# A change to a kernel

A Trainium2 kernel in raw Bass. Each change is traced through the code before it is run; then its result is given, and at the end why.

## The inputs

From the reference program:

~~~python
kernel_name = 'mk_xattn_ffn_d1_seqx_r2_c2380f'
_drawn_inputs = setup_inputs
def setup_inputs(seed: int=0):
    np.random.seed(seed)
    _w = jnp.asarray
    def _rec_inputs():
        import jax
        import jax.numpy as jnp
        _rk = jax.random.key(seed)
        x = -0.0003929 + 0.9999 * jax.random.normal(jax.random.fold_in(_rk, 1), (8, 512, 2048), jnp.float32)
        _lenS = 512 - jax.random.randint(jax.random.fold_in(_rk, 7), (8,), 0, max(1, 512 // 4) + 1, jnp.int32)
        _lenS2 = 512 - jax.random.randint(jax.random.fold_in(_rk, 8), (8,), 0, max(1, 512 // 4) + 1, jnp.int32)
        _ctx_4096P = jax.random.normal(jax.random.fold_in(_rk, 11), (8, 16, 2048), jnp.float32)
        _ctx_4096c = jax.random.dirichlet(jax.random.fold_in(_rk, 511), 0.3 * jnp.ones((16,), jnp.float32), (8, 512))
        _ctx_4096t = jnp.einsum('bsk,bkd->bsd', _ctx_4096c, _ctx_4096P)
        _ctx_4096t = _ctx_4096t * jax.lax.rsqrt(jnp.mean(jnp.square(_ctx_4096t)) + 1e-12) * 0.953939
        ctx_4096 = 2.81802e-05 + 1.00001 * (_ctx_4096t + 0.3 * jax.random.normal(jax.random.fold_in(_rk, 611), (8, 512, 2048), jnp.float32))
        return (x, ctx_4096)
    x, ctx_4096 = _rec_inputs()
    def _L0_xattn_setup():
        import jax, jax.numpy as jnp
        import numpy as np
        EMB_DIM = 256
        HEADS = 8
        key = jax.random.key(seed)
        kq, kk, kv = jax.random.split(key, 3)
        B, C, N = (8, EMB_DIM, 2048)
        q = jax.random.normal(kq, (B, C, N), dtype=jnp.float32)
        k = jax.random.normal(kk, (B, C, N), dtype=jnp.float32)
        v = jax.random.normal(kv, (B, C, N), dtype=jnp.float32)
        return {'q': q, 'k': k, 'v': v}
    _L0_xattn_all = _L0_xattn_setup()
    _L0_xattn_in = {k: v for k, v in _L0_xattn_all.items() if k in ()}
    del _L0_xattn_all
    def _L0_ffn_setup():
        import jax, jax.numpy as jnp
        import numpy as np
        LORA_SCALE = 16.0 / jnp.sqrt(16.0)
        TOP_K = 2
        key = jax.random.key(seed)
        k1, k2, k3, k4 = jax.random.split(key, 4)
        B_, S, D, O, E, R = (4, 1024, 2048, 2048, 4, 16)
        x = jax.random.normal(k1, (B_, S, D), dtype=jnp.float32)
        router_w = jax.random.normal(k2, (E, D), dtype=jnp.float32) * 0.02
        A = jax.random.normal(k3, (E, R, D), dtype=jnp.float32) * 0.02
        B = jax.random.normal(k4, (O,), dtype=jnp.float32)
        B = jax.random.normal(k4, (E, O, R), dtype=jnp.float32) * 0.02
        return {'x': x, 'router_w': router_w, 'A': A, 'B': B}
    _L0_ffn_all = _L0_ffn_setup()
    _L0_ffn_in = {k: v for k, v in _L0_ffn_all.items() if k in ('router_w', 'A', 'B')}
    del _L0_ffn_all
    return {'x': x, 'ctx_4096': ctx_4096, 'L0_ffn_router_w': _L0_ffn_in['router_w'], 'L0_ffn_A': _L0_ffn_in['A'], 'L0_ffn_B': _L0_ffn_in['B']}
def setup_inputs(seed=0):
    import zlib
    import numpy as np
    out = dict(_drawn_inputs(seed))
    spreads = {}
    factors = {}
    for name, (base, spread) in spreads.items():
        noise = np.random.default_rng([zlib.crc32(name.encode()), seed]).standard_normal(out[name].shape)
        drawn = base * np.exp(spread * noise) if base else spread * noise
        out[name] = jnp.asarray(drawn.astype(out[name].dtype))
    for name, factor in factors.items():
        out[name] = (out[name] * factor).astype(out[name].dtype)
    return out
~~~

## The kernel

This version passes the check below.

~~~python
from contextlib import ExitStack
import concourse.bass as bass
from concourse import mybir
P = 128
ALU = mybir.AluOpType
ACT = mybir.ActivationFunctionType
AX = mybir.AxisListType
F32 = mybir.dt.float32
F32R = mybir.dt.float32r
BF16 = mybir.dt.bfloat16
EPS = 1e-5
LORA_SCALE = 4.0
G = 4
CH = 4
NCH = G * CH
DH = 64
E = 4
R = 16
ER = E * R
NQ = ER + E + 1
COL_SUM = ER + E
COL_SQ = 72
COL_BEATS = 74
COL_RANK = COL_BEATS + 2 * E * E
COL_GREC = COL_RANK + E
COL_GSCALE = COL_GREC + 2
COL_MID = COL_GSCALE + 2
VW = P + 2
C_IDENT = 0
C_ONES = P
C_ORDER = 2 * P
C_HALF = 2 * P + 2 * E * E
C_WIDTH = C_HALF + 2
def after(eng, sem, value):
    if value > 0:
        eng.wait_ge(sem, value)
def xattn_lora_moe_kernel(nc, x, xt, ctxt, wt, bt, consts, out):
    N = x.shape[-1]
    NT = x.shape[0] * x.shape[1] // P
    NP = NT // 2
    W = N // G
    H2 = N // 2
    assert W == CH * P and N == NCH * P and P == 2 * DH and NT % 2 == 0
    x_rows = x.rearrange("b c n -> (b c) n")
    FIRST = -8
    LAST = 4 * (NT - 1) + 29
    with ExitStack() as stack:
        def sb(name, shape, dt=F32):
            return stack.enter_context(nc.sbuf_tensor(name, shape, dt))
        def bank(name, shape=(P, 512)):
            return stack.enter_context(nc.psum_tensor(name, list(shape), F32))
        def sem(name):
            return stack.enter_context(nc.semaphore(name))
        ctx_sb = sb("ctx_sb", [P, 4, NCH // 2, VW, 2])
        ek_sb = sb("ek_sb", [P, 2, NCH, P])
        x_sb = sb("x_sb", [P, 4, N])
        y_sb = sb("y_sb", [P, 8, NCH, P])
        attnT = sb("attnT", [P, 4, W])
        sq_a = sb("sq_a", [P, 2, H2])
        sq_b = sb("sq_b", [P, H2])
        sq_sum = sb("sq_sum", [P, 2, P])
        junk = sb("junk", [P, N], BF16)
        max_n = sb("max_n", [P, 2, P])
        kmax = sb("kmax", [P, 2])
        kmax_row = sb("kmax_row", [P, 2, P])
        kv_sb = sb("kv_sb", [P, 2, 2 * (DH + 1)])
        rden = sb("rden", [P, 2, CH])
        rz = sb("rz", [P, 2])
        bn_parts = sb("bn_parts", [P, 4, G, 6])
        bn_out = sb("bn_out", [P, 4, 2])
        x_sum = sb("x_sum", [P, 4])
        negmean1 = sb("negmean1", [P, 4])
        x_sq = sb("x_sq", [P, 4])
        var1e = sb("var1e", [P, 4])
        rstd1 = sb("rstd1", [P, 4])
        nbias1 = sb("nbias1", [P, 4])
        negmean2 = sb("negmean2", [P, 2])
        ex2 = sb("ex2", [P, 2])
        mean_sq = sb("mean_sq", [P, 2])
        var2e = sb("var2e", [P, 2])
        rstd2 = sb("rstd2", [P, 2])
        logits = sb("logits", [P, 2, E])
        lmax = sb("lmax", [P, 2])
        below_max = sb("below_max", [P, 2, E])
        beats_m = sb("beats_m", [P, 2, E, 2 * E])
        gexp = sb("gexp", [P, 2, E])
        gsel = sb("gsel", [P, 2, E])
        gsum = sb("gsum", [P, 2])
        gates = sb("gates", [P, 2, E])
        mid = sb("mid", [P, 2, 2 * ER])
        midT = sb("midT", [P, 2, 2 * P], F32R)
        cst = sb("cst", [P, C_WIDTH])
        w_sb = sb("w_sb", [P, NCH, NQ])
        w_mean = sb("w_mean", [P, ER + E])
        b_hi = sb("b_hi", [P, N], F32R)
        b_lo = sb("b_lo", [P, N], F32R)
        ident = cst[:, C_IDENT:C_IDENT + P]
        ones = cst[:, C_ONES:C_ONES + P]
        order_mask = cst[:, C_ORDER:C_ORDER + 2 * E * E]
        minus_half = cst[:, C_HALF:C_HALF + 1]
        b_rows = sq_a[:].rearrange("p h n -> p (h n)")
        kv_ps = [bank("kv_ps0"), bank("kv_ps1")]
        raw_ps = [bank("raw_ps0", (P, 2, 256)), bank("raw_ps1", (P, 2, 256))]
        num_ps = bank("num_ps", (P, 2, 512))
        delta_ps = [bank("delta_ps0"), bank("delta_ps1")]
        max_ps = num_ps[:, 0, 3 * P:4 * P]
        ctx_landed = [sem(f"ctx_landed{i}") for i in range(4)]
        x_landed = [sem(f"x_landed{i}") for i in range(4)]
        y_landed = [sem(f"y_landed{i}") for i in range(8)]
        out_stored = [sem(f"out_stored{i}") for i in range(8)]
        last_stored = sem("last_stored")
        cst_landed = sem("cst_landed")
        w_landed = sem("w_landed")
        b_landed = sem("b_landed")
        maxT_done = sem("maxT_done")
        kmaxT_done = sem("kmaxT_done")
        kv_done = sem("kv_done")
        num_done = sem("num_done")
        raw_done = sem("raw_done")
        sq_done = sem("sq_done")
        sq_folded = sem("sq_folded")
        sq_summed = sem("sq_summed")
        midT_done = sem("midT_done")
        delta_done = sem("delta_done")
        w_summed = sem("w_summed")
        tables_loaded = sem("tables_loaded")
        row_made = sem("row_made")
        x_summed = sem("x_summed")
        x_squared = sem("x_squared")
        ek_made = sem("ek_made")
        q_made = sem("q_made")
        sq_made = sem("sq_made")
        kv_copied = sem("kv_copied")
        gexp_made = sem("gexp_made")
        hi_made = sem("hi_made")
        w_mean_made = sem("w_mean_made")
        b_hi_made = sem("b_hi_made")
        max_made = sem("max_made")
        kmax_made = sem("kmax_made")
        bn_parts_made = sem("bn_parts_made")
        bn_made = sem("bn_made")
        negmean1_made = sem("negmean1_made")
        var1e_made = sem("var1e_made")
        nbias1_made = sem("nbias1_made")
        rz_made = sem("rz_made")
        rden_made = sem("rden_made")
        attn_made = sem("attn_made")
        out_made = sem("out_made")
        b_lo_made = sem("b_lo_made")
        negmean2_made = sem("negmean2_made")
        ex2_made = sem("ex2_made")
        w_centred = sem("w_centred")
        logits_made = sem("logits_made")
        lmax_made = sem("lmax_made")
        below_made = sem("below_made")
        beats_made = sem("beats_made")
        beats_masked = sem("beats_masked")
        rank_made = sem("rank_made")
        gsel_made = sem("gsel_made")
        gsum_made = sem("gsum_made")
        grec_made = sem("grec_made")
        gscale_made = sem("gscale_made")
        gates_made = sem("gates_made")
        mid_made = sem("mid_made")
        lo_made = sem("lo_made")
        kv_zeroed = sem("kv_zeroed")
        kv_ones_made = sem("kv_ones_made")
        shifted = sem("shifted")
        x1_made = sem("x1_made")
        rstd1_made = sem("rstd1_made")
        mean_sq_made = sem("mean_sq_made")
        var2e_made = sem("var2e_made")
        rstd2_made = sem("rstd2_made")
        def tile_at(q, offset):
            t, g = divmod(q - offset, 4)
            return (t, g) if 0 <= t < NT else (None, g)
        def pair_at(q, offset):
            p, r = divmod(q - 4 - offset, 8)
            return p if r == 0 and 0 <= p < NP else None
        def delta_at(q):
            p, i = divmod(q - 21, 8)
            return (p, i) if 0 <= p < NP else (None, i)
        def chunks(g):
            return slice(g * CH, (g + 1) * CH)
        def cols(g):
            return slice(g * W, (g + 1) * W)
        def pair_slots(p):
            return slice(2 * (p % 4), 2 * (p % 4) + 2)
        block = stack.enter_context(nc.Block())
        @block.sync
        def _(sp):
            PIECES = 2
            CP = NCH // 2 // PIECES
            XW = N // PIECES
            YC = NCH // PIECES
            def load_ctx(t, k):
                c = slice(k * CP, (k + 1) * CP)
                sp.dma_start(ctx_sb[:, t % 4, c, :, :].rearrange("p a c b -> p a (c b)"),
                             ctxt[t][:, c, :, :].rearrange("p a c b -> p a (c b)")).then_inc(ctx_landed[t % 4], 16)
            def load_x(t, k):
                c = slice(k * XW, (k + 1) * XW)
                sp.dma_start(x_sb[:, t % 4, c], x_rows[t * P:(t + 1) * P, c]).then_inc(x_landed[t % 4], 16)
            def load_y(t, k):
                c = slice(k * YC, (k + 1) * YC)
                sp.dma_start(y_sb[:, t % 8, c, :], xt[t][:, c, :]).then_inc(y_landed[t % 8], 16)
            def store(t, k):
                c = slice(k * YC, (k + 1) * YC)
                sp.dma_start(out[t, :, c, :].rearrange("p j c -> p (j c)"),
                             y_sb[:, t % 8, c, :].rearrange("p j c -> p (j c)")).then_inc(out_stored[t % 8], 16)
            def store_last(i):
                c = slice(2 * i, 2 * i + 2)
                sp.dma_start(out[NT - 2:NT, :, c, :].rearrange("t p j c -> p t (j c)"),
                             y_sb[:, pair_slots(NP - 1), c, :].rearrange("p t j c -> p t (j c)")
                             ).then_inc(last_stored, 16)
            def whole(load, t):
                for k in range(PIECES):
                    load(t, k)
            def quarters_done(q, offset):
                return min(q - offset + 1, 4 * NT)
            sp.dma_start(cst[:], consts).then_inc(cst_landed, 16)
            whole(load_ctx, 0)
            whole(load_x, 0)
            whole(load_ctx, 1)
            sp.dma_start(w_sb[:], wt).then_inc(w_landed, 16)
            whole(load_x, 1)
            whole(load_ctx, 2)
            whole(load_y, 0)
            sp.dma_start(b_rows, bt).then_inc(b_landed, 16)
            whole(load_y, 1)
            whole(load_x, 2)
            whole(load_ctx, 3)
            STEP = 4 // PIECES
            for q in range(0, 4 * NT + 28, STEP):
                last = q + STEP - 1
                p, r = divmod(q - 26, 8)
                if 0 <= p < NP - 1:
                    t, k = 2 * p + r // STEP % 2, r // (2 * STEP)
                    after(sp, raw_done, quarters_done(q - 1, 7))
                    sp.wait_ge(out_made, 8 * p + 8 // PIECES * (k + 1))
                    store(t, k)
                t, r = divmod(q + 10, 4)
                if 3 <= t < NT:
                    after(sp, num_done, 4 * (t - 4) + r + STEP)
                    load_x(t, r // STEP)
                t, r = divmod(q, 4)
                if 2 <= t < NT:
                    after(sp, raw_done, quarters_done(q, 7))
                    if t >= 8:
                        sp.wait_ge(out_stored[t % 8], 16 * PIECES * (t // 8))
                    load_y(t, r // STEP)
                t, r = divmod(q + 16, 4)
                if t < NT:
                    sp.wait_ge(kv_done, 4 * (t - 4) + r + STEP)
                    load_ctx(t, r // STEP)
            for i in range(8):
                sp.wait_ge(out_made, 8 * (NP - 1) + i + 1)
                store_last(i)
            for k in range(8):
                uses = len(range(k, NT - 2, 8))
                sp.wait_ge(out_stored[k], 16 * PIECES * uses)
            sp.wait_ge(last_stored, 16 * 8)
        @block.gpsimd
        def _(pool):
            def shift(t, g):
                if t is None:
                    return
                if g == 0:
                    pool.wait_ge(row_made, t + 1)
                after(pool, kv_done, 4 * (t - 2) + g + 1)
                pool.tensor_tensor(ek_sb[:, t % 2, chunks(g), :].rearrange("p (a b) c -> p a b c", b=2),
                                   ctx_sb[:, t % 4, 2 * g:2 * g + 2, 1:P + 1, :].rearrange("p a c b -> p a b c"),
                                   kmax_row[:, t % 2, :].unsqueeze(1).unsqueeze(1).to_broadcast([P, 2, 2, P]),
                                   ALU.subtract).then_inc(shifted, 1)
            def add_x(t, g):
                if t is None:
                    return
                if g == 0:
                    pool.wait_ge(y_landed[t % 8], 32 * (t // 8 + 1))
                pool.wait_ge(attn_made, 4 * t + g + 1)
                y = y_sb[:, t % 8, chunks(g), :].rearrange("p j c -> p (j c)")
                pool.tensor_tensor(y, attnT[:, g, :], y, ALU.add).then_inc(x1_made, 1)
            def root1(q):
                t, g = tile_at(q, 0)
                if t is None or g:
                    return
                i = t % 4
                pool.wait_ge(var1e_made, t + 1)
                pool.tensor_tensor(rstd1[:, i:i + 1], var1e[:, i:i + 1], minus_half, ALU.pow).then_inc(rstd1_made, 1)
            def root2(q):
                p = pair_at(q, 13)
                if p is None:
                    return
                pool.wait_ge(negmean2_made, p + 1)
                pool.tensor_tensor(mean_sq[:], negmean2[:], negmean2[:], ALU.mult).then_inc(mean_sq_made, 1)
                pool.wait_ge(ex2_made, p + 1)
                pool.wait_ge(mean_sq_made, p + 1)
                pool.tensor_tensor(var2e[:], ex2[:], mean_sq[:], ALU.subtract).then_inc(var2e_made, 1)
                pool.wait_ge(var2e_made, p + 1)
                pool.tensor_tensor(rstd2[:], var2e[:], minus_half.to_broadcast([P, 2]),
                                   ALU.pow).then_inc(rstd2_made, 1)
            pool.memset(kv_sb[:], 0.0).then_inc(kv_zeroed, 1)
            pool.wait_ge(kv_zeroed, 1)
            for h in range(2):
                den = h * (DH + 1) + DH
                pool.memset(kv_sb[h * DH:(h + 1) * DH, :, den:den + 1], 1.0).then_inc(kv_ones_made, 1)
                pool.wait_ge(kv_ones_made, h + 1)
            pool.wait_ge(cst_landed, 16)
            for q in range(FIRST, LAST + 1):
                root1(q)
                shift(*tile_at(q, -3))
                root2(q)
                add_x(*tile_at(q, 5))
        @block.tensor
        def _(pe):
            def turn_max(q):
                t, g = tile_at(q, -4)
                if t is None or g:
                    return
                pe.wait_ge(max_made, 4 * t + 4)
                after(pe, attn_made, 4 * (t - 3) + 3)
                pe.transpose(max_ps, max_n[:, t % 2, :], ident).then_inc(maxT_done, 1)
            def spread_kmax(q):
                t, g = tile_at(q, -3)
                if t is None or g:
                    return
                pe.wait_ge(kmax_made, t + 1)
                after(pe, kv_copied, 2 * t - 2)
                pe.transpose(kv_ps[t % 2][:, P:2 * P], kmax[:, t % 2:t % 2 + 1].to_broadcast([P, P]),
                             ident).then_inc(kmaxT_done, 1)
            def kv(t, g):
                if t is None:
                    return
                if g == 0:
                    after(pe, kv_copied, 2 * t - 2)
                    after(pe, sq_summed, min(t - 2, NT))
                if g % 2 == 0:
                    pe.wait_ge(ek_made, 2 * t + g // 2 + 1)
                for j in range(g * CH, (g + 1) * CH):
                    for h in range(2):
                        d = slice(h * DH, (h + 1) * DH)
                        v = slice(h * (DH + 1), (h + 1) * (DH + 1))
                        mm = pe.matmul(kv_ps[t % 2][d, h:h + DH + 1], ek_sb[:, t % 2, j, d],
                                       ctx_sb[:, t % 4, j // 2, v, j % 2],
                                       start=(j == 0), stop=(j == NCH - 1), skip_group_check=True)
                mm.then_inc(kv_done, 1)
            def numerator(t, g):
                if t is None:
                    return
                if g == 0:
                    pe.wait_ge(kv_copied, 2 * t + 2)
                    pe.wait_ge(kmax_made, min(t + 3, NT))
                if g % 2 == 0:
                    pe.wait_ge(q_made, 2 * t + g // 2 + 1)
                after(pe, attn_made, 4 * t + g)
                for j in range(CH):
                    c = g * CH + j
                    at = j % 2 * 2 * (DH + 1)
                    mm = pe.matmul(num_ps[:, j // 2, at:at + 2 * (DH + 1)], x_sb[:, t % 4, c * P:(c + 1) * P],
                                   kv_sb[:, t % 2, :], start=True, stop=True, skip_group_check=True)
                mm.then_inc(num_done, 1)
            def project(t, g):
                if t is None:
                    return
                p, odd = divmod(t, 2)
                if g == 0:
                    after(pe, lo_made, p - 1)
                    if t == 0:
                        pe.wait_ge(w_centred, 1)
                pe.wait_ge(x1_made, 4 * t + g + 1)
                for j in range(g * CH, (g + 1) * CH):
                    for half in range(2):
                        c = slice(half * DH, (half + 1) * DH)
                        mm = pe.matmul(raw_ps[p % 2][c, odd, 0:NQ], y_sb[:, t % 8, j, c], w_sb[:, j, :],
                                       start=(odd == 0 and j == 0), stop=(j == NCH - 1), skip_group_check=True)
                mm.then_inc(raw_done, 1)
            def fold_squares(q):
                t, g = tile_at(q, 10)
                if t is None or g:
                    return
                pe.wait_ge(sq_made, 2 * t + 2)
                after(pe, kv_copied, 2 * min(t + 2, NT))
                after(pe, row_made, min(t + 4, NT))
                for k in range(NCH // 4):
                    for s in range(4):
                        sq = sq_b if k >= 2 else sq_a[:, t % 2, :]
                        at = (4 * k + s) % 8 * P
                        mm = pe.matmul(kv_ps[(t + 1) % 2][32 * s:32 * s + 32, 2 * P:3 * P], ones[:, 0:32],
                                       sq[:, at:at + P], start=(k == 0), stop=(k == 3), skip_group_check=True)
                mm.then_inc(sq_folded, 1)
            def sum_squares(q):
                t, g = tile_at(q, 12)
                if t is None or g:
                    return
                p, odd = divmod(t, 2)
                pe.wait_ge(sq_summed, t + 1)
                pe.matmul(raw_ps[p % 2][:, odd, COL_SQ:COL_SQ + 2], sq_sum[:, t % 2, :], ones[:, 0:2],
                          start=False, stop=True, skip_group_check=True).then_inc(sq_done, 1)
            def turn_mid(q):
                p = pair_at(q, 15)
                if p is None:
                    return
                pe.wait_ge(mid_made, 2 * p + 2)
                for d in range(2):
                    pe.transpose(raw_ps[p % 2][:, d, COL_MID:COL_MID + P], mid[:, d, :], ident).then_inc(midT_done, 1)
            def delta(p, i):
                if p is None:
                    return
                if i == 0:
                    pe.wait_ge(lo_made, p + 1)
                    if p == 0:
                        pe.wait_ge(b_hi_made, 1)
                        pe.wait_ge(b_lo_made, 4)
                after(pe, out_made, 8 * p + i - 1)
                for k in range(2):
                    j = 2 * i + k
                    to = delta_ps[i % 2][:, k * 2 * P:(k + 1) * 2 * P]
                    pe.matmul(to, b_hi[:, j * P:(j + 1) * P], midT[:, p % 2, :], start=True, stop=False)
                    mm = pe.matmul(to, b_lo[:, j * P:(j + 1) * P], midT[:, p % 2, :], start=False, stop=True)
                mm.then_inc(delta_done, 1)
            def sum_w():
                pe.wait_ge(w_landed, 16)
                for j in range(NCH):
                    mm = pe.matmul(raw_ps[1][:, 0, 0:NQ], ones, w_sb[:, j, :], start=(j == 0), stop=(j == NCH - 1))
                mm.then_inc(w_summed, 1)
            pe.wait_ge(cst_landed, 16)
            for _ in range(40):
                pe.transpose(raw_ps[0][:, 0, 0:P], ident, ident)
            for q in range(FIRST, LAST + 1):
                delta(*delta_at(q))
                turn_max(q)
                sum_squares(q)
                if q == 1:
                    sum_w()
                numerator(*tile_at(q, 5))
                spread_kmax(q)
                kv(*tile_at(q, 0))
                project(*tile_at(q, 7))
                fold_squares(q)
                turn_mid(q)
        @block.scalar
        def _(act):
            def spread_row(t):
                if not 0 <= t < NT:
                    return
                act.wait_ge(kmaxT_done, t + 1)
                after(act, shifted, 4 * (t - 1))
                act.activation(kmax_row[:, t % 2, :], kv_ps[t % 2][:, P:2 * P], ACT.Copy).then_inc(row_made, 1)
            def sum_x(t):
                if not 0 <= t < NT or t % 2 == 0:
                    return
                act.wait_ge(x_landed[t % 4], 32 * (t // 4 + 1))
                after(act, x_squared, t // 2)
                act.activation(junk[:], x_sb[:, t % 4, :], ACT.Copy,
                               accum_out=x_sum[:, t % 4:t % 4 + 1]).then_inc(x_summed, 1)
            def square_x(t):
                if not 0 <= t < NT or t % 2 == 0:
                    return
                act.wait_ge(negmean1_made, t // 2 + 1)
                act.activation(junk[:], x_sb[:, t % 4, :], ACT.Square, bias=negmean1[:, t % 4:t % 4 + 1],
                               accum_out=x_sq[:, t % 4:t % 4 + 1]).then_inc(x_squared, 1)
            def keys(t, h):
                if not 0 <= t < NT:
                    return
                act.wait_ge(shifted, 4 * t + 2 * h + 2)
                k = ek_sb[:, t % 2, 8 * h:8 * h + 8, :].rearrange("p j c -> p (j c)")
                act.activation(k, k, ACT.Exp).then_inc(ek_made, 1)
            def queries(t, h):
                if not 0 <= t < NT:
                    return
                act.wait_ge(nbias1_made, t + 1)
                half = x_sb[:, t % 4, h * H2:(h + 1) * H2]
                act.activation(half, half, ACT.Exp, bias=nbias1[:, t % 4:t % 4 + 1],
                               scale=rstd1[:, t % 4:t % 4 + 1]).then_inc(q_made, 1)
            def square_x1(t, h):
                if not 0 <= t < NT:
                    return
                act.wait_ge(x1_made, 4 * t + 2 * h + 2)
                after(act, sq_folded, t if h else t - 1)
                if t == 0 and h == 0:
                    act.wait_ge(b_lo_made, 4)
                to = sq_b[:] if h else sq_a[:, t % 2, :]
                act.activation(to, y_sb[:, t % 8, 8 * h:8 * h + 8, :].rearrange("p j c -> p (j c)"),
                               ACT.Square).then_inc(sq_made, 1)
            def copy_kv(t):
                if not 0 <= t < NT:
                    return
                act.wait_ge(rz_made, 2 * t + 2)
                after(act, num_done, 4 * (t - 1))
                if t == 0:
                    act.wait_ge(kv_ones_made, 2)
                for h in range(2):
                    d = slice(h * DH, (h + 1) * DH)
                    act.activation(kv_sb[d, t % 2, h * (DH + 1):h * (DH + 1) + DH], kv_ps[t % 2][d, 1:DH + 1], ACT.Copy,
                                   scale=rz[d, t % 2:t % 2 + 1]).then_inc(kv_copied, 1)
            def copy_squares(t):
                if not 0 <= t < NT:
                    return
                act.wait_ge(sq_folded, t + 1)
                after(act, sq_done, t - 1)
                act.activation(sq_sum[:, t % 2, :], kv_ps[(t + 1) % 2][:, 2 * P:3 * P], ACT.Copy,
                               scale=1.0 / 32.0).then_inc(sq_summed, 1)
            def gate_exp(q):
                p = pair_at(q, 14)
                if p is None:
                    return
                act.wait_ge(rstd2_made, p + 1)
                act.wait_ge(below_made, p + 1)
                for d in range(2):
                    act.activation(gexp[:, d, :], below_max[:, d, :], ACT.Exp,
                                   scale=rstd2[:, d:d + 1]).then_inc(gexp_made, 1)
            def mid_high(q):
                p = pair_at(q, 16)
                if p is None:
                    return
                act.wait_ge(midT_done, 2 * p + 2)
                after(act, delta_done, 8 * (p - 1))
                act.activation(midT[:, p % 2, :].rearrange("p (d c) -> p d c", d=2),
                               raw_ps[p % 2][:, :, COL_MID:COL_MID + P], ACT.Copy).then_inc(hi_made, 1)
            act.wait_ge(cst_landed, 16)
            act.activation(junk[:, 0:P], ident, ACT.Exp).then_inc(tables_loaded, 1)
            act.wait_ge(tables_loaded, 1)
            for q in range(FIRST, LAST + 1):
                T, r = divmod(q, 4)
                if r == 0:
                    mid_high(q)
                    square_x1(T - 2, 0)
                    copy_kv(T - 1)
                    sum_x(T + 1)
                if r == 1:
                    keys(T, 1)
                    spread_row(T + 1)
                    square_x1(T - 2, 1)
                    queries(T - 1, 1)
                if r == 2:
                    gate_exp(q)
                    square_x(T + 1)
                if r == 3:
                    copy_squares(T - 2)
                    keys(T + 1, 0)
                    queries(T, 0)
                if q == 2:
                    act.wait_ge(w_summed, 1)
                    act.activation(w_mean[:], raw_ps[1][:, 0, 0:ER + E], ACT.Copy,
                                   scale=1.0 / N).then_inc(w_mean_made, 1)
                if q == 0:
                    act.wait_ge(b_landed, 16)
                    act.activation(b_hi[:], b_rows, ACT.Copy).then_inc(b_hi_made, 1)
        @block.vector
        def _(dve):
            def max_part(t, g):
                if t is None:
                    return
                if g == 0:
                    dve.wait_ge(ctx_landed[t % 4], 32 * (t // 4 + 1))
                    after(dve, maxT_done, t - 1)
                c = slice(g * 32, (g + 1) * 32)
                dve.tensor_reduce(max_n[:, t % 2, c], ctx_sb[:, t % 4, :, 1 + g * 32:33 + g * 32, :].rearrange("p a c b -> p c a b"), AX.XY,
                                  ALU.max).then_inc(max_made, 1)
            def max_whole(q):
                t, g = tile_at(q, -4)
                if t is None or g:
                    return
                dve.wait_ge(maxT_done, t + 1)
                after(dve, num_done, 4 * (t - 3) + 4)
                after(dve, kmaxT_done, t - 1)
                dve.tensor_reduce(kmax[:, t % 2:t % 2 + 1], max_ps, AX.X, ALU.max).then_inc(kmax_made, 1)
            def bn_part(t, g):
                if t is None or t % 2:
                    return
                if g == 0:
                    dve.wait_ge(x_landed[t % 4], 32 * (t // 4 + 1))
                dve.bn_stats(bn_parts[:, t % 4, g, :], x_sb[:, t % 4, cols(g)]).then_inc(bn_parts_made, 1)
            def ln1_mean(q):
                t, g = tile_at(q, -3)
                if t is None or g or t % 2 == 0:
                    return
                dve.wait_ge(x_summed, t // 2 + 1)
                dve.tensor_scalar(negmean1[:, t % 4:t % 4 + 1], x_sum[:, t % 4:t % 4 + 1], -1.0 / N, None,
                                  ALU.mult).then_inc(negmean1_made, 1)
            def ln1_var(q):
                t, g = tile_at(q, -1)
                if t is None or g:
                    return
                i = t % 4
                if t % 2:
                    dve.wait_ge(x_squared, t // 2 + 1)
                    dve.tensor_scalar(var1e[:, i:i + 1], x_sq[:, i:i + 1], 1.0 / N, EPS, ALU.mult,
                                      ALU.add).then_inc(var1e_made, 1)
                else:
                    dve.wait_ge(bn_parts_made, 2 * t + 4)
                    dve.bn_aggr(bn_out[:, i, :], bn_parts[:, i, :, :].rearrange("p g s -> p (g s)")).then_inc(bn_made, 1)
                    dve.wait_ge(bn_made, t // 2 + 1)
                    dve.tensor_scalar(var1e[:, i:i + 1], bn_out[:, i, 1:2], EPS, None, ALU.add).then_inc(var1e_made, 1)
            def ln1_bias(q):
                t, g = tile_at(q, 1)
                if t is None or g:
                    return
                i = t % 4
                dve.wait_ge(rstd1_made, t + 1)
                if t % 2:
                    dve.tensor_scalar(nbias1[:, i:i + 1], negmean1[:, i:i + 1], rstd1[:, i:i + 1], None,
                                      ALU.mult).then_inc(nbias1_made, 1)
                else:
                    dve.tensor_scalar(nbias1[:, i:i + 1], bn_out[:, i, 0:1], rstd1[:, i:i + 1], -1.0, ALU.mult,
                                      ALU.mult).then_inc(nbias1_made, 1)
            def kv_recip(q):
                t, g = tile_at(q, 4)
                if t is None or g:
                    return
                dve.wait_ge(kv_done, 4 * t + 4)
                after(dve, kv_copied, 2 * t - 2)
                for h in range(2):
                    d = slice(h * DH, (h + 1) * DH)
                    den = h * (DH + 1)
                    dve.reciprocal(rz[d, t % 2:t % 2 + 1], kv_ps[t % 2][d, den:den + 1]).then_inc(rz_made, 1)
            heads = num_ps[:, :, 0:4 * (DH + 1)].rearrange("p b (k w) -> p b k w", w=DH + 1)
            def normalise(t, g):
                if t is None:
                    return
                dve.wait_ge(num_done, 4 * t + g + 1)
                dve.reciprocal(rden[:], heads[:, :, :, DH]).then_inc(rden_made, 1)
                dve.wait_ge(rden_made, 4 * t + g + 1)
                after(dve, x1_made, 4 * (t - 1) + g + 1)
                dve.tensor_tensor(attnT[:, g, :].rearrange("p (b k d) -> p b k d", b=2, d=DH),
                                  heads[:, :, :, 0:DH], rden[:].unsqueeze(3).to_broadcast([P, 2, CH, DH]),
                                  ALU.mult).then_inc(attn_made, 1)
            def add_delta(p, i):
                if p is None:
                    return
                dve.wait_ge(delta_done, 8 * p + i + 1)
                y = y_sb[:, pair_slots(p), 2 * i:2 * i + 2, :]
                dve.tensor_tensor(y, delta_ps[i % 2][:].rearrange("p (j t c) -> p t j c", j=2, t=2), y,
                                  ALU.add).then_inc(out_made, 1)
            def gate_centre(p):
                raw = raw_ps[p % 2]
                dve.wait_ge(raw_done, 8 * p + 8)
                dve.wait_ge(sq_done, 2 * p + 2)
                dve.tensor_scalar(negmean2[:], raw[:, :, COL_SUM], -1.0 / N, None, ALU.mult).then_inc(negmean2_made, 1)
                dve.tensor_scalar(ex2[:], raw[:, :, COL_SQ], 1.0 / N, EPS, ALU.mult, ALU.add).then_inc(ex2_made, 1)
            def gate_logits(p):
                lg = raw_ps[p % 2][:, :, ER:ER + E]
                dve.wait_ge(raw_done, 8 * p + 8)
                dve.tensor_copy(logits[:], lg).then_inc(logits_made, 1)
                dve.tensor_reduce(lmax[:], lg, AX.X, ALU.max).then_inc(lmax_made, 1)
            def gate_below(p):
                dve.wait_ge(lmax_made, p + 1)
                dve.tensor_tensor(below_max[:], raw_ps[p % 2][:, :, ER:ER + E],
                                  lmax[:].unsqueeze(2).to_broadcast([P, 2, E]), ALU.subtract).then_inc(below_made, 1)
            def centre_weights():
                dve.wait_ge(w_mean_made, 1)
                w = w_sb[:, :, 0:ER + E]
                dve.tensor_tensor(w, w, w_mean[:].unsqueeze(1).to_broadcast([P, NCH, ER + E]),
                                  ALU.subtract).then_inc(w_centred, 1)
            def beats(p):
                return raw_ps[p % 2][:, :, COL_BEATS:COL_BEATS + 2 * E * E].rearrange("p t (i j) -> p t i j", i=E)
            def gate_beats(p, part):
                dve.wait_ge(logits_made, p + 1)
                them = raw_ps[p % 2][:, :, ER:ER + E].unsqueeze(2).to_broadcast([P, 2, E, E])
                it = logits[:].unsqueeze(3).to_broadcast([P, 2, E, E])
                dve.tensor_tensor(beats(p)[:, :, :, part * E:(part + 1) * E], them, it,
                                  ALU.is_ge if part else ALU.is_gt).then_inc(beats_made, 1)
            def gate_mask(p):
                dve.wait_ge(beats_made, 2 * p + 2)
                dve.tensor_tensor(beats_m[:].rearrange("p t i j -> p t (i j)"),
                                  raw_ps[p % 2][:, :, COL_BEATS:COL_BEATS + 2 * E * E],
                                  order_mask.unsqueeze(1).to_broadcast([P, 2, 2 * E * E]),
                                  ALU.mult).then_inc(beats_masked, 1)
            def rank(p):
                return raw_ps[p % 2][:, :, COL_RANK:COL_RANK + E]
            def gate_rank(p):
                dve.wait_ge(beats_masked, p + 1)
                dve.tensor_reduce(rank(p), beats_m[:], AX.X, ALU.add).then_inc(rank_made, 1)
            def gate_select(p):
                dve.wait_ge(rank_made, p + 1)
                dve.wait_ge(gexp_made, 2 * p + 2)
                dve.scalar_tensor_tensor(out=gsel[:], in0=rank(p), scalar=2.0, in1=gexp[:], op0=ALU.is_lt,
                                         op1=ALU.mult).then_inc(gsel_made, 1)
            def gate_sum(p):
                dve.wait_ge(gsel_made, p + 1)
                dve.tensor_reduce(gsum[:], gsel[:], AX.X, ALU.add).then_inc(gsum_made, 1)
            def gate_scale(p):
                grec = raw_ps[p % 2][:, :, COL_GREC]
                gscale = raw_ps[p % 2][:, :, COL_GSCALE]
                dve.wait_ge(gsum_made, p + 1)
                dve.reciprocal(grec, gsum[:]).then_inc(grec_made, 1)
                dve.wait_ge(grec_made, p + 1)
                dve.scalar_tensor_tensor(out=gscale, in0=grec, scalar=LORA_SCALE, in1=rstd2[:], op0=ALU.mult,
                                         op1=ALU.mult).then_inc(gscale_made, 1)
                dve.wait_ge(gscale_made, p + 1)
                dve.tensor_tensor(gates[:], gscale.unsqueeze(2).to_broadcast([P, 2, E]), gsel[:],
                                  ALU.mult).then_inc(gates_made, 1)
            def gate_mid(p):
                dve.wait_ge(gates_made, p + 1)
                after(dve, midT_done, 2 * p)
                for d in range(2):
                    dve.tensor_tensor(
                        mid[:, d, :].rearrange("p (k e r) -> p k e r", k=2, e=E),
                        raw_ps[p % 2][:, d, 0:ER].rearrange("p (e r) -> p e r", e=E).unsqueeze(1)
                        .to_broadcast([P, 2, E, R]),
                        gates[:, d, :].unsqueeze(1).unsqueeze(3).to_broadcast([P, 2, E, R]),
                        ALU.mult).then_inc(mid_made, 1)
            def mid_low(q):
                p = pair_at(q, 16)
                if p is None:
                    return
                dve.wait_ge(hi_made, p + 1)
                rows = slice(ER, 2 * ER)
                low = midT[rows, p % 2, :].rearrange("p (d c) -> p d c", d=2)
                dve.tensor_tensor(low, raw_ps[p % 2][rows, :, COL_MID:COL_MID + P], low.bitcast(F32),
                                  ALU.subtract).then_inc(lo_made, 1)
            for q in range(FIRST, LAST + 1):
                early = q < 0
                if early:
                    max_whole(q)
                a, b, c = pair_at(q, 13), pair_at(q, 14), pair_at(q, 15)
                if b is not None:
                    gate_beats(b, 0)
                if c is not None:
                    gate_mid(c)
                max_part(*tile_at(q, -8))
                kv_recip(q)
                if a is not None:
                    gate_centre(a)
                if b is not None:
                    gate_beats(b, 1)
                    gate_mask(b)
                mid_low(q)
                bn_part(*tile_at(q, -5))
                add_delta(*delta_at(q))
                if a is not None:
                    gate_logits(a)
                if b is not None:
                    gate_rank(b)
                if not early:
                    max_whole(q)
                normalise(*tile_at(q, 5))
                if a is not None:
                    gate_below(a)
                if b is not None:
                    gate_select(b)
                    gate_sum(b)
                    gate_scale(b)
                ln1_mean(q)
                ln1_var(q)
                ln1_bias(q)
                if q == 4:
                    centre_weights()
                if 0 <= q < 4:
                    if q == 0:
                        dve.wait_ge(b_hi_made, 1)
                    dve.tensor_tensor(b_lo[:, cols(q)], b_rows[:, cols(q)], b_hi[:, cols(q)].bitcast(F32),
                                      ALU.subtract).then_inc(b_lo_made, 1)
_INS = ["x", "ctx_4096", "L0_ffn_router_w", "L0_ffn_A", "L0_ffn_B"]
def _layout(x, ctx, router_w, A, B):
    import numpy as np
    nb, c, n = x.shape
    nt = nb * c // P
    def turned(a):
        return np.asarray(a).reshape(nt, P, NCH, P).transpose(0, 3, 2, 1)
    ctxt = np.ones((nt, P, NCH // 2, VW, 2), np.float32)
    ctxt[..., 1:P + 1, :] = turned(ctx).reshape(nt, P, NCH // 2, 2, P).transpose(0, 1, 2, 4, 3)
    wt = np.ones((P, NCH, NQ), np.float32)
    wt[..., 0:ER] = np.asarray(A).reshape(ER, NCH, P).transpose(2, 1, 0)
    wt[..., ER:ER + E] = np.asarray(router_w).reshape(E, NCH, P).transpose(2, 1, 0)
    b = np.asarray(B).transpose(0, 2, 1).reshape(ER, n)
    bt = np.concatenate([b, b], axis=0)
    consts = np.zeros((P, C_WIDTH), np.float32)
    consts[:, C_IDENT:C_IDENT + P] = np.eye(P, dtype=np.float32)
    consts[:, C_ONES:C_ONES + P] = 1.0
    order = np.zeros((E, 2 * E), np.float32)
    for e in range(E):
        order[e, e + 1:E] = 1.0
        order[e, E:E + e] = 1.0
    consts[:, C_ORDER:C_ORDER + 2 * E * E] = order.reshape(-1)
    consts[:, C_HALF:C_HALF + 2] = -0.5
    return {"x": x, "xt": turned(x), "ctxt": ctxt, "wt": wt, "bt": bt, "consts": consts}
def kernel(**inputs):
    import numpy as np
    import concourse.bacc as _bacc
    from concourse import mybir as _mybir
    from concourse.bass_utils import run_bass_kernel_spmd as _run
    nc = _bacc.Bacc("TRN2", target_bir_lowering=False, num_devices=1)
    laid = _layout(*[np.ascontiguousarray(inputs[name]) for name in _INS])
    arrays, args = {}, []
    for name, a in laid.items():
        a = np.ascontiguousarray(a)
        arrays[f"in_{name}_dram"] = a
        args.append(nc.dram_tensor(f"in_{name}_dram", a.shape, _mybir.dt.from_np(a.dtype), kind="ExternalInput").ap())
    shape = laid["xt"].shape
    args.append(nc.dram_tensor("out_0_dram", shape, _mybir.dt.float32, kind="ExternalOutput").ap())
    xattn_lora_moe_kernel(nc, *args)
    r = _run(nc, [arrays], core_ids=[0])
    turned = np.asarray(r.results[0]["out_0_dram"]).reshape(shape)
    return np.ascontiguousarray(turned.transpose(0, 3, 2, 1)).reshape(inputs["x"].shape)
~~~

## The check

Each version is built for the chip and then run in the instruction-level simulator with its race detector on. The run must end, and the outputs must be finite and agree with the reference within bounds. A version can fail by a data race, a semaphore race, a deadlock, NaN or inf, wrong values, a read of memory that it has not written, or a refusal by the build. The simulator fills memory that was never written with NaN and refuses most reads of bytes that still belong to an earlier tile.

## Change 1, to the kernel above

~~~diff
--- before.py
+++ after.py
@@ -44,6 +44,7 @@
     x_rows = x.rearrange("b c n -> (b c) n")
     FIRST = -8
     LAST = 4 * (NT - 1) + 29
+    BY_POOL = (1, 4, 7)
     with ExitStack() as stack:
         def sb(name, shape, dt=F32):
             return stack.enter_context(nc.sbuf_tensor(name, shape, dt))
@@ -146,6 +147,8 @@
         rden_made = sem("rden_made")
         attn_made = sem("attn_made")
         out_made = sem("out_made")
+        out_made_pool = sem("out_made_pool")
+        delta_copied = sem("delta_copied")
         b_lo_made = sem("b_lo_made")
         negmean2_made = sem("negmean2_made")
         ex2_made = sem("ex2_made")
@@ -180,6 +183,9 @@
         def delta_at(q):
             p, i = divmod(q - 21, 8)
             return (p, i) if 0 <= p < NP else (None, i)
+        def adds_ahead(i):
+            by_pool = sum(1 for k in BY_POOL if k <= i)
+            return i + 1 - by_pool, by_pool
         def chunks(g):
             return slice(g * CH, (g + 1) * CH)
         def cols(g):
@@ -253,7 +259,9 @@
                     sp.wait_ge(kv_done, 4 * (t - 4) + r + STEP)
                     load_ctx(t, r // STEP)
             for i in range(8):
-                sp.wait_ge(out_made, 8 * (NP - 1) + i + 1)
+                by_dve, by_pool = adds_ahead(i)
+                sp.wait_ge(out_made, 8 * (NP - 1) + by_dve)
+                after(sp, out_made_pool, by_pool)
                 store_last(i)
             for k in range(8):
                 uses = len(range(k, NT - 2, 8))
@@ -298,6 +306,14 @@
                 pool.wait_ge(var2e_made, p + 1)
                 pool.tensor_tensor(rstd2[:], var2e[:], minus_half.to_broadcast([P, 2]),
                                    ALU.pow).then_inc(rstd2_made, 1)
+            def add_delta_last(p, i):
+                if p != NP - 1 or i not in BY_POOL:
+                    return
+                k = BY_POOL.index(i)
+                pool.wait_ge(delta_copied, k + 1)
+                y = y_sb[:, pair_slots(p), 2 * i:2 * i + 2, :]
+                pool.tensor_tensor(y, attnT[:, k, :].rearrange("p (j t c) -> p t j c", j=2, t=2), y,
+                                   ALU.add).then_inc(out_made_pool, 1)
             pool.memset(kv_sb[:], 0.0).then_inc(kv_zeroed, 1)
             pool.wait_ge(kv_zeroed, 1)
             for h in range(2):
@@ -310,6 +326,7 @@
                 shift(*tile_at(q, -3))
                 root2(q)
                 add_x(*tile_at(q, 5))
+                add_delta_last(*delta_at(q))
         @block.tensor
         def _(pe):
             def turn_max(q):
@@ -393,12 +410,17 @@
                     return
                 p, odd = divmod(t, 2)
                 pe.wait_ge(sq_summed, t + 1)
+                if t == NT - 1:
+                    pe.wait_ge(rank_made, NP)
                 pe.matmul(raw_ps[p % 2][:, odd, COL_SQ:COL_SQ + 2], sq_sum[:, t % 2, :], ones[:, 0:2],
                           start=False, stop=True, skip_group_check=True).then_inc(sq_done, 1)
             def turn_mid(q):
                 p = pair_at(q, 15)
                 if p is None:
                     return
+                if p == NP - 1:
+                    for _ in range(24):
+                        pe.transpose(num_ps[:, 0, 3 * P:4 * P], ident, ident)
                 pe.wait_ge(mid_made, 2 * p + 2)
                 for d in range(2):
                     pe.transpose(raw_ps[p % 2][:, d, COL_MID:COL_MID + P], mid[:, d, :], ident).then_inc(midT_done, 1)
@@ -410,7 +432,12 @@
                     if p == 0:
                         pe.wait_ge(b_hi_made, 1)
                         pe.wait_ge(b_lo_made, 4)
-                after(pe, out_made, 8 * p + i - 1)
+                if p < NP - 1:
+                    after(pe, out_made, 8 * p + i - 1)
+                else:
+                    by_dve, by_pool = adds_ahead(i - 2)
+                    after(pe, out_made, 8 * p + by_dve)
+                    after(pe, delta_copied, by_pool)
                 for k in range(2):
                     j = 2 * i + k
                     to = delta_ps[i % 2][:, k * 2 * P:(k + 1) * 2 * P]
@@ -508,6 +535,13 @@
                 for d in range(2):
                     act.activation(gexp[:, d, :], below_max[:, d, :], ACT.Exp,
                                    scale=rstd2[:, d:d + 1]).then_inc(gexp_made, 1)
+            def copy_delta_last(p, i):
+                if p != NP - 1 or i not in BY_POOL:
+                    return
+                if i == BY_POOL[0]:
+                    act.wait_ge(x1_made, 4 * NT)
+                act.wait_ge(delta_done, 8 * p + i + 1)
+                act.activation(attnT[:, BY_POOL.index(i), :], delta_ps[i % 2][:], ACT.Copy).then_inc(delta_copied, 1)
             def mid_high(q):
                 p = pair_at(q, 16)
                 if p is None:
@@ -538,6 +572,7 @@
                     copy_squares(T - 2)
                     keys(T + 1, 0)
                     queries(T, 0)
+                copy_delta_last(*delta_at(q))
                 if q == 2:
                     act.wait_ge(w_summed, 1)
                     act.activation(w_mean[:], raw_ps[1][:, 0, 0:ER + E], ACT.Copy,
@@ -626,6 +661,8 @@
                                   ALU.mult).then_inc(attn_made, 1)
             def add_delta(p, i):
                 if p is None:
+                    return
+                if p == NP - 1 and i in BY_POOL:
                     return
                 dve.wait_ge(delta_done, 8 * p + i + 1)
                 y = y_sb[:, pair_slots(p), 2 * i:2 * i + 2, :]
@@ -713,28 +750,35 @@
                 if early:
                     max_whole(q)
                 a, b, c = pair_at(q, 13), pair_at(q, 14), pair_at(q, 15)
-                if b is not None:
+                if b is not None and b < NP - 1:
                     gate_beats(b, 0)
                 if c is not None:
                     gate_mid(c)
                 max_part(*tile_at(q, -8))
                 kv_recip(q)
+                if a == NP - 1:
+                    gate_logits(a)
+                    gate_below(a)
+                    gate_beats(a, 0)
+                    gate_beats(a, 1)
+                    gate_mask(a)
+                    gate_rank(a)
                 if a is not None:
                     gate_centre(a)
-                if b is not None:
+                if b is not None and b < NP - 1:
                     gate_beats(b, 1)
                     gate_mask(b)
                 mid_low(q)
                 bn_part(*tile_at(q, -5))
                 add_delta(*delta_at(q))
-                if a is not None:
+                if a is not None and a < NP - 1:
                     gate_logits(a)
-                if b is not None:
+                if b is not None and b < NP - 1:
                     gate_rank(b)
                 if not early:
                     max_whole(q)
                 normalise(*tile_at(q, 5))
-                if a is not None:
+                if a is not None and a < NP - 1:
                     gate_below(a)
                 if b is not None:
                     gate_select(b)
~~~

### Trace

1. The hunks in order.
 - `BY_POOL = (1, 4, 7)`, two new semaphores, and the helper `adds_ahead(i)`.
 - SP: the final stores wait on `out_made` and `out_made_pool`.
 - Pool: `add_delta_last` reads `attnT`, and reads and writes `y_sb`.
 - PE: `sum_squares` for t = NT-1 waits on `rank_made`; `turn_mid` for the last pair writes 24 transposes into `num_ps` bank 0; `delta` has new waits for the last pair.
 - ACT: `copy_delta_last` copies `delta_ps` to `attnT`.
 - DVE: `add_delta` skips three pieces, and the gate steps of the last pair move to offset 13.

2. Sizes. x is (8, 512, 2048), so NT = 32, NP = 16, LAST = 153. For p = 15, `delta_at` gives q = 141..148 for i = 0..7. All lie inside the loop.

3. Does `adds_ahead` count rightly? The values (dve, pool) for i = 0..7 are (1,0), (1,1), (2,1), (3,1), (3,2), (4,2), (5,2), (5,3). DVE adds i = 0, 2, 3, 5, 6, so `out_made` goes from 120 to 125. `store_last(7)` waits for 125 and 3, which are exactly reachable. `store_last(1)` waits for 121 and 1, which covers piece 1. The main-loop stores take only p < 15 and wait for at most 120, so the skipped increments do not reach them.

4. Is a delta bank overwritten before it is read?
 - i = 0 uses `adds_ahead(-2)` = (-1, 0), a wait for 119, which is the add (14, 6) on bank 0.
 - i = 1 waits for 120, the add (14, 7).
 - i = 2 waits for 121, DVE's i = 0.
 - i = 3 waits for `delta_copied` 1, the ACT copy of i = 1.
 - i = 4 waits for 122, DVE's i = 2.
 - i = 5 waits for 123, i = 3.
 - i = 6 waits for `delta_copied` 2, the copy of i = 4.
 - i = 7 waits for 124, i = 5.
 
 Each write follows the last reader of its own bank. ACT reads one bank while PE writes the other, and each ACT copy waits on `delta_done` 8*15+i+1. No collision remains here.

5. Is `attnT` free when ACT writes it? Its last writer is `normalise(31, g)` and its last reader is Pool `add_x`. Before the first copy ACT executes `act.wait_ge(x1_made, 4 * NT)`, that is 128, the final `add_x`, which itself waited for `attn_made`. The later copies, k = 1 and 2, follow that wait on the same queue and use other slices. Pool reads slice k only after `delta_copied` k+1. Slice width W = 512 equals the bank's 512 columns.

6. Layout and legality. PE puts chunk k at columns 256k, each holding two tiles of 128, so the order is (j t c). Pool views `attnT` as `p t j c`, the same view DVE uses on PSUM, against y of [P,2,2,128]. ACT may read PSUM. Pool touches only SBUF, as the Trainium skill's PSUM page requires of GpSimd.

7. Can Pool's write to y race its earlier users? The projection read of y is behind `raw_done` 128; the ACT square goes through `sq_made`, `sq_folded`, `sq_summed`, `sq_done` 32, then `negmean2_made`, `rstd2`, gates, mid, `lo_made` 16, and so to delta. `add_x` wrote y on Pool, and `x1_made` heads the same chain. DVE's own adds touch other chunks. Stores of pair 15 wait as in step 3. Slots 6 and 7 get no later load.

8. The moved gate block runs at q = 137 on DVE. `gate_logits(15)` waits for `raw_done` 128, given by `project(31,3)` at PE q = 134. `gate_below` waits for `lmax_made` 16. `gate_beats` waits for `logits_made` 16; two increments bring `beats_made` from 30 to 32, which `gate_mask` wants; `beats_masked` 16 feeds `gate_rank`. Every same-engine read after write keeps its wait. Are the shared buffers free? Pair 14 finished `gate_select` at q = 130, after waiting for `gexp_made` 30, so ACT has read `below_max`; `logits` and `beats_m` are used only on DVE, which by then has waited for `beats_made` 30 in `gate_mask` and `rank_made` 15 in `gate_select`, so their earlier readers are complete.

9. Bank conflict in `raw_ps[1]`: DVE now works there before the square sum. `sum_squares(30)` runs at PE q = 132, before the projection that raises 128, and the matmuls complete in order. `sum_squares(31)` waits for `rank_made` 16. Does that cover `gate_below`, whose own semaphore PE does not wait on? It was issued before `gate_beats`, and rank depends on the beats through waits; the VectorE page of the Trainium skill says an unheld next op can start earlier, yet the queue is strict FIFO, and two full semaphore round trips (`beats_made`, `beats_masked`) stand between it and rank's completion. The bank is quiet when the matmul starts. DVE next touches it in `gate_centre`, after `sq_done` 32.

10. Value of that square sum. `start=False` onto columns 72 and 73 of the odd half: the bits were cleared by `project(30,0)`'s start, and no matmul wrote those columns since. DVE writes leave the bits alone, as the PSUM page says, so the matmul overwrites. Columns 74..109, beats and rank, are not touched, and `rank` is still intact for `gate_select` at q = 138.

11. Deadlock around the new wait. PE stops at q = 136 for `rank_made` 16. DVE must get to q = 137 without later PE work. At q = 136 it needs `delta(14,3)`, issued by PE before `sum_squares` in that trip. At q = 137 the gate block precedes `add_delta(14,4)` and needs no square sum. `gate_centre` then waits for `sq_done`, which PE now gives. ACT's `copy_squares(31)` needs `sq_done` 30 from t = 29. No cycle forms.

12. The tail. `gate_exp(15)` at q = 138 has `below_made` 16 and `rstd2_made` 16; `gate_select` waits for `gexp_made` 32. Pool's `root2(15)` at q = 137 precedes its first `delta_copied` wait at q = 142. ACT `mid_high(15)` at q = 140 precedes the copy at q = 142, the copies follow at q = 145 and 148, and PE's i = 3 needs only the first copy. All of them advance.

13. The 24 transposes at q = 139 write `num_ps[:, 0, 384:512]`. Earlier readers there are `max_whole(31)` and `normalise`. PE already waited for `kmax_made` 32, and for `x1_made` 128 in `project(31,3)`, which implies `attn_made` 128. Nothing reads the bank later, so the junk is harmless; `ident` was landed.

14. Weighing. Every count reaches its waited value and each new reader has its writer. The riskiest access is `sum_squares(31)` entering the bank where DVE already holds beats and rank, closed by `pe.wait_ge(rank_made, NP)`. Next is ACT's reuse of `attnT`, closed by the `x1_made` wait. The forecast is that the version passes.

Verdict before the run: it passes the check (chance of passing: 91 in 100).

### Result

The version passed the check.

## Why change 1 passed

A near version failed with a data race:

~~~text
PsumBankConflict: PSUM bank conflict (core 0): DVE READ(raw_ps1) and the earlier PE WRITE(raw_ps1) both use PSUM bank 3, partitions 0-31, and nothing orders them: the earlier instruction is PE instruction #3718 and engine DVE is only synchronized with PE instructions through #3717.
Prior Instruction I-6091 :  PE Matmult wait:S[sq_summed]>=32 out=[dt.float32@raw_ps1_set+328:[[512, 128], [1, 2]]] in=[dt.float32@cst_set+128:[[290, 128], [1, 2]], dt.float32@sq_sum_set+128:[[256, 128], [1, 128]]] start_tensor_calc=False stop_tensor_calc=True tile_size=(128, 128) tile_position=(0, 0)  update:S[sq_done]++1
[cut]
~~~

From that version to this one:

~~~diff
--- before.py
+++ after.py
@@ -411,4 +411,6 @@
                 p, odd = divmod(t, 2)
                 pe.wait_ge(sq_summed, t + 1)
+                if t == NT - 1:
+                    pe.wait_ge(rank_made, NP)
                 pe.matmul(raw_ps[p % 2][:, odd, COL_SQ:COL_SQ + 2], sq_sum[:, t % 2, :], ones[:, 0:2],
                           start=False, stop=True, skip_group_check=True).then_inc(sq_done, 1)
@@ -755,6 +757,13 @@
                 max_part(*tile_at(q, -8))
                 kv_recip(q)
+                if a == NP - 1:
+                    gate_logits(a)
+                    gate_below(a)
+                    gate_beats(a, 0)
+                    gate_beats(a, 1)
+                    gate_mask(a)
+                    gate_rank(a)
                 if a is not None:
-                    gate_logits(a)
+                    gate_centre(a)
                 if b is not None and b < NP - 1:
                     gate_beats(b, 1)
@@ -763,12 +772,6 @@
                 bn_part(*tile_at(q, -5))
                 add_delta(*delta_at(q))
-                if a is not None:
-                    gate_below(a)
-                    if a == NP - 1:
-                        gate_beats(a, 0)
-                        gate_beats(a, 1)
-                        gate_mask(a)
-                        gate_rank(a)
-                    gate_centre(a)
+                if a is not None and a < NP - 1:
+                    gate_logits(a)
                 if b is not None and b < NP - 1:
                     gate_rank(b)
@@ -776,4 +779,6 @@
                     max_whole(q)
                 normalise(*tile_at(q, 5))
+                if a is not None and a < NP - 1:
+                    gate_below(a)
                 if b is not None:
                     gate_select(b)
~~~

The weakest place is bank `raw_ps1` around the last square sum. For pair 15 DVE now runs its gate steps, from `gate_logits` to `gate_rank`, there at q = 137, before `gate_centre` waits for `sq_done` 32. `gate_logits` waits only for `raw_done` 128, which `project(31,3)` raises at q = 134, while `sum_squares(31)` is issued at q = 136. `if t == NT - 1: pe.wait_ge(rank_made, NP)` puts that matmul after the DVE chain, and `gate_centre` starts only after `sq_done`.

The near version called `gate_logits(a)` ahead of `gate_centre` with no wait in PE. Its message names the matmul with `S[sq_summed]>=32`, which is `sum_squares(31)`, against a DVE read, likely the one in `gate_logits`. DVE was synchronized only through #3717, likely the end of `delta(14,3)`, issued just before.

Earlier pairs were covered at the same offset: `normalise` waited for a numerator that PE issues after `sum_squares`. At q = 136 no numerator is left.

The rule, from the message and the PSUM page of the Trainium skill: two engines on one bank and quadrant must be ordered, even at different columns.

No cycle forms: the DVE chain up to `gate_rank` needs nothing PE issues from `sum_squares(31)` on.

On a chip. No chip run of this version is shown, and a pass in the simulator leaves that open.

The trace in hindsight. The forecast was right. Step 9 decided it, with step 11 showing that the new wait cannot deadlock. Recounted: the `adds_ahead` pairs, the bank waits 119 to 124, `out_made` 125 with `out_made_pool` 3, `beats_made` 30 to 32, and q = 134, 136, 137, 139 and 142 all hold. The pass settles, for the simulator, step 9's doubt about `gate_below`, step 5's reuse of `attnT` and step 13's idle transposes. Step 9 did not say why only the last pair needs the PE wait: in this version earlier pairs run `gate_centre`, with its `sq_done` wait, before `gate_logits`, and the `normalise` wait that also covers them is absent at q = 136. No step rested on left-out lines.

To carry over. When DVE reads of a PSUM bank move ahead of the wait for PE's last matmul into it, check that PE waits for them instead, and recheck the final trip, where waits of other pipeline stages that ordered earlier trips have run out.
